# A change to a kernel

A Trainium2 kernel in raw Bass. Each change is traced through the code before it is run; then its result is given, and at the end why.

## The inputs

From the reference program:

~~~python
kernel_name = 'mk_adj_resnorm_d2_adj_r2_b4ab22'
_drawn_inputs = setup_inputs
def setup_inputs(seed: int=0):
    np.random.seed(seed)
    _w = jnp.asarray
    def _rec_inputs():
        import jax
        import jax.numpy as jnp
        _gk = jax.random.key(seed)
        x = -0.0002928 + 1 * jax.random.normal(jax.random.fold_in(_gk, 1), (8, 1024, 128), jnp.float32)
        _w = (1.0 + jnp.arange(1024, dtype=jnp.float32)) ** (-0.5)
        _w = _w / _w.mean()
        _pij = jnp.clip(0.00390625 * _w[:, None] * _w[None, :], 0.0, 1.0)
        _a = jax.random.uniform(jax.random.fold_in(_gk, 2), (1024, 1024)) < _pij
        adj = _a.astype(jnp.int32)
        return (x, adj)
    x, adj = _rec_inputs()
    def _L0_gnn_setup():
        import jax, jax.numpy as jnp
        import numpy as np
        NEG_BIG = -9000000000000000.0
        key = jax.random.key(seed)
        k1, k2, k3, k4 = jax.random.split(key, 4)
        bs, N, Fin, Fout = (8, 1024, 128, 128)
        x = jax.random.normal(k1, (bs, N, Fin), dtype=jnp.float32)
        adj = jax.random.randint(k2, (N, N), 0, 2, dtype=jnp.int32)
        W = jax.random.normal(k3, (Fin, Fout), dtype=jnp.float32) * (1.414 / np.sqrt(Fin))
        a = jax.random.normal(k4, (2 * Fout, 1), dtype=jnp.float32) * 0.1
        return {'x': x, 'adj': adj, 'W': W, 'a': a}
    _L0_gnn_all = _L0_gnn_setup()
    _L0_gnn_in = {k: v for k, v in _L0_gnn_all.items() if k in ('W', 'a')}
    del _L0_gnn_all
    def _L1_gnn_setup():
        import jax, jax.numpy as jnp
        import numpy as np
        ALPHA = 0.2
        EPS = 1e-06
        key = jax.random.key(seed)
        ks = jax.random.split(key, 8)
        B, N, D, H = (2, 1024, 128, 8)
        dh = D // H
        x = jax.random.normal(ks[0], (B, N, D), dtype=jnp.float32)
        adj = jax.random.randint(ks[1], (N, N), 0, 2, dtype=jnp.int32)
        adj = jnp.maximum(adj, jnp.eye(N, dtype=jnp.int32))
        p = jax.random.uniform(ks[2], (B, N, N), dtype=jnp.float32)
        prior = p / jnp.sum(p, axis=-1, keepdims=True)
        W = jax.random.normal(ks[3], (H, D, dh), dtype=jnp.float32) * (1.0 / np.sqrt(D))
        a_src = jax.random.normal(ks[4], (H, dh), dtype=jnp.float32) * (1.0 / np.sqrt(dh))
        a_dst = jax.random.normal(ks[5], (H, dh), dtype=jnp.float32) * (1.0 / np.sqrt(dh))
        beta_tilde = jnp.ones((), dtype=jnp.float32)
        W_out = jax.random.normal(ks[6], (D, D), dtype=jnp.float32) * (1.0 / np.sqrt(D))
        return {'x': x, 'adj': adj, 'prior': prior, 'W': W, 'a_src': a_src, 'a_dst': a_dst, 'beta_tilde': beta_tilde, 'W_out': W_out}
    _L1_gnn_all = _L1_gnn_setup()
    _L1_gnn_in = {k: v for k, v in _L1_gnn_all.items() if k in ('W', 'a_src', 'a_dst', 'beta_tilde', 'W_out')}
    del _L1_gnn_all
    return {'x': x, 'adj': adj, 'L0_gnn_W': _L0_gnn_in['W'], 'L0_gnn_a': _L0_gnn_in['a'], 'L1_gnn_W': _L1_gnn_in['W'], 'L1_gnn_a_src': _L1_gnn_in['a_src'], 'L1_gnn_a_dst': _L1_gnn_in['a_dst'], 'L1_gnn_beta_tilde': _L1_gnn_in['beta_tilde'], 'L1_gnn_W_out': _L1_gnn_in['W_out']}
def setup_inputs(seed=0):
    import zlib
    import numpy as np
    out = dict(_drawn_inputs(seed))
    spreads = {}
    factors = {}
    for name, (base, spread) in spreads.items():
        noise = np.random.default_rng([zlib.crc32(name.encode()), seed]).standard_normal(out[name].shape)
        drawn = base * np.exp(spread * noise) if base else spread * noise
        out[name] = jnp.asarray(drawn.astype(out[name].dtype))
    for name, factor in factors.items():
        out[name] = (out[name] * factor).astype(out[name].dtype)
    return out
~~~

## The kernel

This version passes the check below. Parts that the changes do not touch are left out, as marked.

~~~python
import concourse.bass as bass
from concourse import mybir
from contextlib import ExitStack
F32 = mybir.dt.float32
BF16 = mybir.dt.bfloat16
U8 = mybir.dt.uint8
FP8 = mybir.dt.float8e4
I32 = mybir.dt.int32
ALU = mybir.AluOpType
ACT = mybir.ActivationFunctionType
AX = mybir.AxisListType
RMAX = bass.bass_isa.ReduceOp.max
P = 128
BS, N, D, H = 8, 1024, 128, 8
NT = N // P
DH = D // H
NH = BS * H
KW = DH + 1
VW = 2 * KW
SLOPE = 0.2
LN_EPS = 1e-5
LOG_EPS = 1e-6
STEEP = 2.0 ** 60
EDGE_SHIFT = 5
EDGE_BYTE = 1 << EDGE_SHIFT
EDGE = 0.125
AC = (5, 7, 5, 5, 5, 7, 5, 6)
NC = 4
ACT_X1T, ACT_PROJ = 2, 5
DVE_NORM, DVE_PROJ = 2, 5
DVE_FINISH1, DVE_NORM1 = 5, 7
PE_X1T = 3
class Links:
    def __init__(self, eng, sem, per):
        self.eng, self.sem, self.per = eng, sem, per
    def begin(self, b):
        self.b, self.k = b, 0
    def link(self, ins):
        self.k += 1
        ins.then_inc(self.sem, 1)
        self.eng.wait_ge(self.sem, self.b * self.per + self.k)
    def end(self):
        assert self.k == self.per, (self.k, self.per)
def gnn_kernel(nc, x, adj, w0, a0, w1, a_src, a_dst, beta, w_out, out):
    ctx = ExitStack()
    with ctx:
        def sb(name, shape, dt=F32, where=ctx):
            return where.enter_context(nc.sbuf_tensor(name, shape, dt))
        def sem(name):
            return ctx.enter_context(nc.semaphore(name))
        x1_dram = nc.dram_tensor("x1_scratch", (BS, N, D), F32, kind="Internal").ap()
        es_dram = nc.dram_tensor("es_scratch", (NH, N), F32, kind="Internal").ap()
# ... lines 53 to 59 left out
        Wa1 = sb("Wa1", [P, P])
        W1 = sb("W1", [P, D + 2 * H])
        WoT = sb("WoT", [P, D])
        xp = sb("xp", [P, NT, BS * D])
        edes = sb("edes", [P, NT, 2, NH])
        csum3 = sb("csum3", [P, NH, VW, 3], BF16)
        csr = sb("csr", [1, D])
        crow0 = [sb(f"crow0{q}", [P, 3, D + 1], BF16) for q in range(2)]
        BD = sb("BD", [P, NT, NH, 2])
        R1 = sb("R1", [P, NT, NH])
        cmps = sb("cmps", [P, NH, 2, NT])
        cmph = [sb(f"cmph{q}", [P, 2, NT]) for q in range(4)]
        edp = sb("edp", [P, NT, NH])
        esm = sb("esm", [P, NT, NH])
        Dexp = sb("Dexp", [P, NT, NH])
        m64 = sb("m64", [P, NH])
        M64 = sb("M64", [P, NH])
        lp = sb("lp", [P, 1])
        tiny = sb("tiny", [P, 8])
        stats = sb("stats", [P, NT, 6])
# ... lines 80 to 82 left out
        lneps = sb("lneps", [P, NT])
# ... lines 84 to 86 left out
        idle = sb("idle", [P, 1])
        idle_v = sb("idle_v", [P, 1])
        L0 = ExitStack()
        Pt = [sb(f"Pt{q}", [P, NT, N], F32, L0) for q in range(2)]
        xin = [sb(f"xin{q}", [P, NT, D], F32, L0) for q in range(2)]
        xres0 = [sb(f"xres0{q}", [P, NT, D], F32, L0) for q in range(2)]
        hA = [sb(f"hA{q}", [P, NT, D + 1], F32, L0) for q in range(2)]
        x1b = sb("x1b", [P, NT, D], F32, L0)
        xT = sb("xT", [P, N], F32, L0)
        Rb = sb("Rb", [P, N], F32, L0)
        hp = [sb(f"hp{q}", [P, NT, D], F32, L0) for q in range(2)]
        et = sb("et", [P, NT, D], F32, L0)
        es_row = sb("es_row", [H, N], F32, L0)
        csx = [sb(f"csx_{q}", [P, 1], F32, L0) for q in range(2)]
# ... lines 101 to 116 left out
        C = [sb(f"C{q}", [P, NT, N], U8) for q in range(2)]
        srow = [sb(f"srow{q}", [P, N]) for q in range(4)]
        Hm = [sb(f"Hm{q}", [P, NT, N], FP8) for q in range(2)]
        V = [sb(f"V{q}", [P, NT, VW, 3]) for q in range(4)]
        sb("pad", [P, (2 * N * NT - 4 * 3 * VW * NT * 4) // 4])
        C += [sb(f"C{q}", [P, NT, N], U8) for q in range(2, NC)]
        xres = sb("xres", [P, NT, D])
        hT = sb("hT", [P, N])
        Sb = sb("Sb", [P, NT, H, VW])
        hc = sb("hc", [P, NT, D])
        yout = sb("yout", [P, NT, D])
        XT = ctx.enter_context(nc.psum_tensor("XT", [P, 1024], F32))
        HH = ctx.enter_context(nc.psum_tensor("HH", [P, 3, 512], F32))
        OUT = ctx.enter_context(nc.psum_tensor("OUT", [P, 3, 512], F32))
        cs0_ps = HH[0:1, 2, 258:386]
        cs1_ps = HH[0:1, 2, 300:428]
        acc = [HH[:, 0:2, :], OUT[:, 0:2, :]]
        TP = XT
        OPb = [HH[:, 2, :], OUT[:, 2, :]]
        def third(t, w):
            return [(t[:, 0:2, 0:3 * w].rearrange("p k (t w) -> p k t w", w=w), 0, 6),
                    (t[:, 2, 0:2 * w].rearrange("p (t w) -> p t w", w=w), 6, 8)]
        adj_ld = [sem(f"adj_ld{s}") for s in range(4)]
        w_ld, const_ok = sem("w_ld"), sem("const_ok")
        gi_ok, gT_ps, gt_ok, gtn_ok = sem("gi_ok"), sem("gT_ps"), sem("gt_ok"), sem("gtn_ok")
        deg_ps, empty_ok = sem("deg_ps"), sem("empty_ok")
        wT_ps, wT_ok, wa_ps, w_ok = sem("wT_ps"), sem("wT_ok"), sem("wa_ps"), sem("w_ok")
# ... lines 144 to 149 left out
        relu_ok, P_ok, out_ps, out_rd, min_ok, elu_ok = [sem(n) for n in
            ("relu_ok", "P_ok", "out_ps", "out_rd", "min_ok", "elu_ok")]
        rs_ok, rs1_ok = sem("rs_ok"), sem("rs1_ok")
        mv_ok, x1_ok, x1_st, x1T_ps, x1T_ok = [sem(n) for n in
            ("mv_ok", "x1_ok", "x1_st", "x1T_ps", "x1T_ok")]
        xp_ps, xp_ok, ed_ok, es_ps, es_ok, es_st = [sem(n) for n in
            ("xp_ps", "xp_ok", "ed_ok", "es_ps", "es_ok", "es_st")]
        f_lnk, m_lnk, n_lnk, p_lnk, pf_lnk, pm_lnk = [sem(n) for n in
            ("f_lnk", "m_lnk", "n_lnk", "p_lnk", "pf_lnk", "pm_lnk")]
        pad_ok, cmp_ok = sem("pad_ok"), sem("cmp_ok")
        ed_mx, ed_gmx, edp_ok, bexp_ok, head_ok, z_lnk = [sem(n) for n in
            ("ed_mx", "ed_gmx", "edp_ok", "bexp_ok", "head_ok", "z_lnk")]
        srow_ld = [sem(f"srow_ld{q}") for q in range(4)]
        V_ok, v_lnk, ccmp_a, ccmp_v, hm_ok, hd_ps, red_ok = [sem(n) for n in
            ("V_ok", "v_lnk", "ccmp_a", "ccmp_v", "hm_ok", "hd_ps", "red_ok")]
        hc_ok, hT_ps, hT_ok, op_ps, op_rd, y_ok, y_st, xres_ld = [sem(n) for n in
            ("hc_ok", "hT_ps", "hT_ok", "op_ps", "op_rd", "y_ok", "y_st", "xres_ld")]
        k_lnk, t_lnk, mv1_ok, pt_lnk = [sem(n) for n in ("k_lnk", "t_lnk", "mv1_ok", "pt_lnk")]
        x_t = x.rearrange("b (t p) d -> b p t d", p=P)
        x1_t = x1_dram.rearrange("b (t p) d -> b p t d", p=P)
        out_t = out.rearrange("b (t p) d -> b p t d", p=P)
        adj_t = adj.rearrange("(t p) j -> t p j", p=P)
        N_W = 8
        def l0_steps(eng, body):
            body(0, 0, 0)
            body(1, 1, 0)
            with eng.Fori(0, (BS - 4) // 2) as t:
                body(t * 2 + 2, 0, t + 1)
                body(t * 2 + 3, 1, t + 1)
            body(BS - 2, 0, BS // 2 - 1)
            body(BS - 1, 1, BS // 2 - 1)
        def is_first(b):
            return isinstance(b, int) and b == 0
        def before(b, n):
            return isinstance(b, int) and b < n
        def is_last(b):
            return isinstance(b, int) and b == BS - 1
        block = ctx.enter_context(nc.Block())
        @block.sync
        def _(sp):
# ... lines 190 to 213 left out
            def store_es(b):
                sp.wait_ge(es_ok, b + 1)
                sp.dma_start(es_dram[bass.ds(b * H, H), :], es_row[:]).then_inc(es_st, 16)
            def store_x1(b):
                sp.wait_ge(x1_ok, b + 1)
                sp.dma_start(x1_t[bass.ds(b, 1)].rearrange("o p t d -> (o p) t d")
                             if not isinstance(b, int) else x1_t[b], x1b[:]).then_inc(x1_st, 16)
            def step(b, q):
                if not (isinstance(b, int) and b >= BS - 2):
                    load_in(b, q)
                if not before(b, 2):
                    store_es(b - 2)
                if not is_first(b):
                    store_x1(b - 1)
                    if not is_last(b):
                        load_res(b - 1, 1 - q)
# ... lines 230 to 232 left out
                step(t * 2 + 2, 0)
                step(t * 2 + 3, 1)
            step(BS - 2, 0)
            step(BS - 1, 1)
            sp.wait_ge(es_st, 16)
            sp.wait_ge(cmp_ok, 1)
            sp.wait_ge(out_ps, BS - 1)
            def load_row(b, h):
                n = b * H + h
                if not (isinstance(b, int) and n < 4):
                    sp.wait_ge(ccmp_a, n - 3)
                    sp.wait_ge(ccmp_v, n - 3)
                sp.dma_start(srow[h % 4][:], es_dram[bass.ds(n, 1), :].rearrange("o n -> (o n)")
                             .partition_broadcast(P)).then_inc(srow_ld[h % 4], 16)
                sp.dma_start(cmph[h % 4][:].rearrange("p k t -> p (k t)"),
                             cmps[:, bass.ds(n, 1), :, :].rearrange("p o k t -> p (o k t)")).then_inc(srow_ld[h % 4], 16)
            for h in range(4):
                load_row(0, h)
            store_es(6)
            store_x1(7)
            store_es(7)
            for h in range(4, H):
                load_row(0, h)
            sp.wait_ge(es_st, 16 * BS)
            with sp.Fori(1, BS) as b:
                for h in range(H):
                    load_row(b, h)
        @block.gpsimd
        def _(pool):
            pool.memset(ident[:], 0.0).then_inc(set_lnk, 1)
            pool.wait_ge(set_lnk, 1)
# ... lines 264 to 275 left out
            for q in range(2):
                pool.memset(crow0[q][0:1, 0, D:D + 1], float(N))
                pool.memset(hA[q][:, :, D:D + 1], 1.0)
            pool.memset(emptyb[:], 0.0).then_inc(pad_ok, 1)
            pf = Links(pool, pf_lnk, 1)
            pm = Links(pool, pm_lnk, 1)
            def front(b):
                pf.begin(b)
                pool.wait_ge(mx_ok, b + 1)
                if not is_first(b):
                    pool.wait_ge(R_ok, b)
                pool.tensor_tensor(idle[:], lneps[:, 0:1], lneps[:, 0:1], ALU.add)
                pf.link(pool.partition_all_reduce(smax[:, 1:2], smax[:, 0:1], P, RMAX))
                pool.tensor_tensor(smax[:, 2:3], smax[:, 1:2], rslope[:], ALU.mult).then_inc(gmx_ok, 1)
                pf.end()
            def rsqrt(links, b, ready, done):
                links.begin(b)
                pool.wait_ge(ready, b + 1)
                links.link(pool.tensor_tensor(rstd_e[:], mv[:, :, 1], lneps[:], ALU.add))
                pool.tensor_tensor(rstd[:], rstd_e[:], mhalf[:], ALU.pow).then_inc(done, 1)
                links.end()
            front(0)
            pool.memset(csum3[:], 0.0).then_inc(set_lnk, 1)
            pool.wait_ge(set_lnk, 5)
            pool.memset(csum3[0:1, :, VW - 1, 0], float(N)).then_inc(pad_ok, 1)
            def step(b, q, _):
                if not is_last(b):
                    front(b + 1)
                if not is_first(b):
                    rsqrt(pm, b - 1, mv_ok, rs_ok)
            l0_steps(pool, step)
            rsqrt(pm, BS - 1, mv_ok, rs_ok)
            pool.wait_ge(ed_mx, 1)
            pool.partition_all_reduce(M64[:], m64[:], P, RMAX).then_inc(ed_gmx, 1)
            pool.wait_ge(head_ok, 1)
            vl = Links(pool, v_lnk, 2)
            def values(b, h):
                n = b * H + h
                vl.begin(n)
                if not (isinstance(b, int) and n < 4):
                    pool.wait_ge(hd_ps, n - 3)
                v = V[h % 4]
                bdn = BD[:, :, bass.ds(n, 1), :].rearrange("p t o k -> p t (o k)")
                f0 = bass.ds(b * D + h * DH, DH)
                vk = v[:, :, :, 0].rearrange("p t (k f) -> p t k f", k=2)
                for k in range(2):
                    pool.tensor_tensor(vk[:, :, k, 0:DH], xp[:, :, f0],
                                       bdn[:, :, k:k + 1].to_broadcast([P, NT, DH]), ALU.mult)
                vl.link(pool.tensor_copy(vk[:, :, :, DH:KW].rearrange("p t k o -> p t (k o)"), bdn))
                hi = v[:].bitcast(BF16).rearrange("p t f (k u) -> p (t f) k u", u=2)[:, :, :, 1]
                w = v[:].rearrange("p t f k -> p (t f) k")
                vl.link(pool.tensor_tensor(w[:, :, 1], w[:, :, 0], hi[:, :, 0], ALU.subtract))
                pool.tensor_tensor(w[:, :, 2], w[:, :, 1], hi[:, :, 1], ALU.subtract).then_inc(V_ok, 1)
                vl.end()
            pt = Links(pool, pt_lnk, 1)
            def l1_batch(b):
                for h in range(H):
                    values(b, h)
                    if h == H - 1 and not is_first(b):
                        rsqrt(pt, b - 1, mv1_ok, rs1_ok)
            l1_batch(0)
            with pool.Fori(1, BS) as b:
# ... lines 338 to 340 left out
        def _(act):
# ... lines 342 to 352 left out
            def negate_mask(t0, t1):
                a.activation(GtN[:, t0:t1, :], Gt[:, t0:t1, :], ACT.Copy, scale=-1.0, saturate=False)\
                 .then_inc(gtn_ok, 1)
            bdl = Links(act, bd_lnk, 3)
            def copy_xT(b, q):
                act.wait_ge(xT_ps, b + 1)
                a.activation(xT[:], XT[:], ACT.Copy, accum_out=csx[q][:]).then_inc(xT_ok, 1)
# ... lines 360 to 377 left out
            def scores(b, q, between):
                act.wait_ge(R_ok, b + 1)
                if not (isinstance(b, int) and b < 2):
                    act.wait_ge(out_ps, b - 1)
                for c in range(NT):
                    a.activation(Pt[q][:, c, :], Rb[:], ACT.Relu, scale=bd[q][:, c:c + 1],
                                 bias=bd[q][:, 2 * NT + c:2 * NT + c + 1]).then_inc(relu_ok, 1)
                    if between and c in between:
                        between[c]()
            def copy_x1T(b):
                act.wait_ge(x1T_ps, b + 1)
                a.activation(xT[:], XT[:], ACT.Copy, accum_out=csx1[:]).then_inc(x1T_ok, 1)
            def copy_proj(b):
                act.wait_ge(ed_ok, b + 1)
                for v, t0, t1 in third(HH, D + 2 * H):
                    o = xp[:, t0:t1, bass.ds(b * D, D)]
                    last = a.activation(o if t0 else o.rearrange("p (k t) d -> p k t d", k=2),
                                        v[..., 0:D], ACT.Copy)
                last.then_inc(xp_ok, 1)
                act.wait_ge(es_ps, b + 1)
                if not is_first(b):
                    act.wait_ge(es_st, b * 16)
                a.activation(es_row[:], XT[0:H, :], ACT.Copy).then_inc(es_ok, 1)
            def elu(b):
                act.wait_ge(min_ok, b + 1)
                a.activation(et[:], et[:], ACT.Exp).then_inc(elu_ok, 1)
            def step(b, q, _):
                if not is_last(b):
                    front(b + 1, 1 - q)
                between = {}
                if not before(b, 2):
                    between[ACT_X1T] = lambda: copy_x1T(b - 2)
                    between[ACT_PROJ] = lambda: copy_proj(b - 2)
                if is_last(b):
                    elu(b - 1)
                    for c in sorted(between):
                        between[c]()
                else:
                    scores(b + 1, 1 - q, between)
                if not (isinstance(b, int) and b >= BS - 2):
                    copy_xT(b + 2, q)
            copy_xT(0, 0)
            front(0, 0)
            scores(0, 0, None)
            copy_xT(1, 1)
            act.wait_ge(gt_ok, NT)
            act.wait_ge(w_ok, 1)
            act.wait_ge(gT_ps, NT)
            l0_steps(act, step)
            def compare(b, h):
                n = b * H + h
                act.wait_ge(srow_ld[h % 4], (b * 2 + h // 4 + 1) * 32)
                if not (isinstance(b, int) and n < NC):
                    act.wait_ge(hm_ok, n - NC + 1)
                for c in range(AC[h]):
                    last = a.activation(C[h % NC][:, c, :], srow[h % 4][:], ACT.Sigmoid, scale=STEEP,
                                        bias=cmph[h % 4][:, 0, c:c + 1])
                last.then_inc(ccmp_a, 1)
            for k in range(2):
                compare(0, k)
                negate_mask(k * 4, k * 4 + 4)
            copy_x1T(BS - 2)
            copy_proj(BS - 2)
            elu(BS - 1)
            copy_x1T(BS - 1)
            copy_proj(BS - 1)
            act.wait_ge(edp_ok, 1)
            a.activation(BD[:, :, :, 0], edp[:], ACT.Exp, bias=lp[:])
            a.activation(Dexp[:], edp[:], ACT.Exp, scale=SLOPE, bias=lp[:])
            a.activation(R1[:], esm[:], ACT.Exp, scale=1.0 - SLOPE).then_inc(bexp_ok, 1)
            def copy_hT(b):
                act.wait_ge(hT_ps, b + 1)
                a.activation(hT[:], TP[:], ACT.Copy).then_inc(hT_ok, 1)
            def store_y(b):
                act.wait_ge(y_ok, b + 1)
                act.dma_start(out_t[b] if isinstance(b, int) else
                              out_t[bass.ds(b, 1)].rearrange("o p t d -> (o p) t d"), yout[:]).then_inc(y_st, 16)
            def load_res(b):
                act.dma_start(xres[:], x1_t[b] if isinstance(b, int) else
                              x1_t[bass.ds(b, 1)].rearrange("o p t d -> (o p) t d")).then_inc(xres_ld, 16)
            def l1_batch(b):
                for h in range(2 if is_first(b) else 0, H):
                    compare(b, h)
                    if h == 3 and not is_first(b):
                        if not before(b, 2):
                            store_y(b - 2)
                        load_res(b - 1)
                    if h == 5 and not is_first(b):
                        copy_hT(b - 1)
# ... lines 467 to 477 left out
        def _(dve):
# ... lines 479 to 543 left out
            def scores(b, q, between):
                for c in range(NT):
                    if between and c in between:
                        between[c]()
                    dve.wait_ge(relu_ok, b * NT + c + 1)
                    v.scalar_tensor_tensor(Pt[q][:, c, :], Pt[q][:, c, :], bd[q][:, NT + c:NT + c + 1],
                                           Gt[:, c, :].bitcast(U8), ALU.add, ALU.mult).then_inc(P_ok, 1)
# ... lines 551 to 579 left out
            def finish(b, q, half):
                nl.begin(b)
                dve.wait_ge(xr0_ld[q], (half + 1) * 16)
                nl.link(v.scalar_tensor_tensor(hp[q][:], hp[q][:], 0.0, xres0[q][:], ALU.max, ALU.add))
                dve.wait_ge(elu_ok, b + 1)
                nl.link(v.scalar_tensor_tensor(hp[q][:], et[:], -1.0, hp[q][:], ALU.add, ALU.add))
                layernorm_stats(nl, hp[q], mv_ok)
                nl.end()
# ... lines 588 to 592 left out
            def normalise(b, q):
                dve.wait_ge(rs_ok, b + 1)
                if not is_first(b):
                    dve.wait_ge(x1_st, b * 16)
                    dve.wait_ge(x1T_ps, b)
                layernorm_scale(x1b, hp[q]).then_inc(x1_ok, 1)
            def proj(b):
# ... lines 600 to 609 left out
                three_parts(pl, cs1_ps.rearrange("o (h f) -> o h f", h=H),
                            csr[:].rearrange("o (h f) -> o h f", h=H), *c3).then_inc(ed_ok, 1)
                edn = edes[:, :, 0, bass.ds(b * H, H)].rearrange("p t e -> p e t")
                v.tensor_scalar(cmps[:, bass.ds(b * H, H), 0, :], edn, STEEP, None, ALU.mult)
                v.tensor_scalar(cmps[:, bass.ds(b * H, H), 1, :], edn, -1.0, None, ALU.mult).then_inc(cmp_ok, 1)
                pl.end()
            def step(b, q, half):
                if not is_last(b):
                    front(b + 1, 1 - q)
                if not is_first(b):
                    finish(b - 1, 1 - q, half + q - 1)
                between = {}
                if not before(b, 2):
                    between[DVE_PROJ] = lambda: proj(b - 2)
                if not is_first(b):
                    between[DVE_NORM] = lambda: normalise(b - 1, 1 - q)
                if is_last(b):
                    for c in sorted(between, reverse=True):
                        between[c]()
                    compare(0, 0)
                    compare(0, 1)
                else:
                    scores(b + 1, 1 - q, between)
                divide(b, q)
            def compare(b, h):
                n = b * H + h
                dve.wait_ge(srow_ld[h % 4], (b * 2 + h // 4 + 1) * 32)
                if not (isinstance(b, int) and n < NC):
                    dve.wait_ge(hm_ok, n - NC + 1)
                for c in range(AC[h], NT):
                    last = v.tensor_scalar(C[h % NC][:, c, :], srow[h % 4][:], cmph[h % 4][:, 1, c:c + 1], None,
                                           ALU.is_gt)
                last.then_inc(ccmp_v, 1)
            front(0, 0)
            mask_all()
            dve.wait_ge(gt_ok, NT)
            scores(0, 0, {4: empty_rows})
            l0_steps(dve, step)
            proj(BS - 2)
            finish(BS - 1, 1, BS // 2 - 1)
            normalise(BS - 1, 1)
            proj(BS - 1)
            dve.wait_ge(cmp_ok, BS)
            v.tensor_reduce(m64[:], edes[:, :, 0, :].rearrange("p t e -> p e t"), AX.X, ALU.max).then_inc(ed_mx, 1)
            dve.wait_ge(ed_gmx, 1)
            mb = M64[:].unsqueeze(1).to_broadcast([P, NT, NH])
            v.tensor_tensor(edp[:], edes[:, :, 0, :], mb, ALU.subtract)
            v.tensor_tensor(esm[:], edes[:, :, 1, :], mb, ALU.add).then_inc(edp_ok, 1)
            dve.wait_ge(bexp_ok, 1)
            dve.wait_ge(out_ps, BS)
            v.tensor_scalar(BD[:, :, :, 1], Dexp[:], -1.0, None, ALU.mult).then_inc(head_ok, 1)
            kl = Links(dve, k_lnk, 3)
            tl = Links(dve, t_lnk, 1)
            def mask(b, h):
                n = b * H + h
                dve.wait_ge(ccmp_a, n + 1)
                dve.wait_ge(ccmp_v, n + 1)
                if not (isinstance(b, int) and n < 2):
                    dve.wait_ge(hd_ps, n - 1)
                v.scalar_tensor_tensor(Hm[h % 2][:].rearrange("p t n -> p (t n)").bitcast(I32),
                                       C[h % NC][:].rearrange("p t n -> p (t n)").bitcast(I32), EDGE_SHIFT,
                                       Gt[:].rearrange("p t n -> p (t n)").bitcast(I32),
                                       ALU.logical_shift_left, ALU.bitwise_and).then_inc(hm_ok, 1)
            def parts(b, h):
                n = b * H + h
                dve.wait_ge(hd_ps, n + 1)
                if h == 0 and not is_first(b):
                    dve.wait_ge(hc_ok, b)
                v.tensor_reduce(Sb[:, :, h, :].rearrange("p (k t) c -> p k t c", k=2),
                                acc[h % 2][:, :, 0:4 * VW * 3].rearrange("p k (t c s) -> p k t c s", s=3, c=VW),
                                AX.X, ALU.add).then_inc(red_ok, 1)
# ... lines 681 to 709 left out
            def l1_batch(b):
                for h in range(1, H + 1):
# ... lines 712 to 718 left out
                    elif not is_first(b):
                        parts(b - 1, H - 1)
                    mask(bb, hh)
                    if not is_first(b):
                        if h == 1:
                            combine(b - 1)
                        if h == DVE_FINISH1:
                            finish1(b - 1)
                        if h == DVE_NORM1:
                            normalise1(b - 1)
            mask(0, 0)
            dve.wait_ge(x1_st, 16 * BS)
            l1_batch(0)
            with dve.Fori(1, BS - 1) as b:
                l1_batch(b)
# ... lines 734 to 740 left out
        def _(pe):
# ... lines 742 to 806 left out
                              xT[:, k * 512:(k + 1) * 512], start=True, stop=True)
                last.then_inc(es_ps, 1)
            def step(b, q, half):
                if not is_last(b):
                    front(b + 1, 1 - q)
                products(b, q, 0, PE_X1T)
                if not before(b, 2):
# ... lines 814 to 839 left out
            pe.wait_ge(empty_ok, 1)
            transpose_x(1, 1, 0)
            l0_steps(pe, step)
            for b in (BS - 2, BS - 1):
                transpose_x1(b, BS)
                proj(b)
            pe.wait_ge(head_ok, 1)
            pe.wait_ge(es_ok, BS)
            pe.wait_ge(xp_ok, BS)
            pe.wait_ge(out_rd, BS)
            pe.wait_ge(gtn_ok, 2)
            def head(b, h):
# ... lines 852 to 881 left out
                last.then_inc(op_ps, 1)
            def l1_batch(b):
                for h in range(1, H):
                    head(b, h)
                    if not is_first(b):
                        if h == 1:
                            transposes(b - 1)
                        if h == 3:
# ... lines 890 to 899 left out
_INS = ['x', 'adj', 'L0_gnn_W', 'L0_gnn_a', 'L1_gnn_W', 'L1_gnn_a_src', 'L1_gnn_a_dst', 'L1_gnn_beta_tilde',
        'L1_gnn_W_out']
def kernel(**inputs):
# ... lines 903 to 908 left out
    for name in _INS:
# ... lines 910 to 913 left out
        args.append(nc.dram_tensor(f"in_{name}_dram", a.shape, _mybir.dt.from_np(a.dtype), kind="ExternalInput").ap())
    out = nc.dram_tensor("out_0_dram", (BS, N, D), F32, kind="ExternalOutput").ap()
# ... lines 916 to 919 left out
~~~

## The check

Each version is built for the chip and then run in the instruction-level simulator with its race detector on. The run must end, and the outputs must be finite and agree with the reference within bounds. A version can fail by a data race, a semaphore race, a deadlock, NaN or inf, wrong values, a read of memory that it has not written, or a refusal by the build. The simulator fills memory that was never written with NaN and refuses most reads of bytes that still belong to an earlier tile.

## Change 1, to the kernel above

~~~diff
--- before.py
+++ after.py
@@ -28,7 +28,9 @@
 NC = 4
 ACT_X1T, ACT_PROJ = 2, 5
 DVE_NORM, DVE_PROJ = 2, 5
+T_FINISH, T_TABLES, T_X1T = 2, 3, 4
 DVE_FINISH1, DVE_NORM1 = 5, 7
+PE_LAST = 5
 PE_X1T = 3
 class Links:
     def __init__(self, eng, sem, per):
@@ -60,7 +62,7 @@
         Wa1 = sb("Wa1", [P, P])
         W1 = sb("W1", [P, D + 2 * H])
         WoT = sb("WoT", [P, D])
-        xp = sb("xp", [P, NT, BS * D])
+        xp = sb("xp", [P, NT, NH, KW])
         edes = sb("edes", [P, NT, 2, NH])
         csum3 = sb("csum3", [P, NH, VW, 3], BF16)
         csr = sb("csr", [1, D])
@@ -69,11 +71,11 @@
         R1 = sb("R1", [P, NT, NH])
         cmps = sb("cmps", [P, NH, 2, NT])
         cmph = [sb(f"cmph{q}", [P, 2, NT]) for q in range(4)]
-        edp = sb("edp", [P, NT, NH])
-        esm = sb("esm", [P, NT, NH])
-        Dexp = sb("Dexp", [P, NT, NH])
-        m64 = sb("m64", [P, NH])
-        M64 = sb("M64", [P, NH])
+        edp = sb("edp", [P, NT, H])
+        esm = sb("esm", [P, NT, H])
+        Dexp = sb("Dexp", [P, NT, H])
+        m8 = sb("m8", [P, H])
+        M8 = sb("M8", [P, H])
         lp = sb("lp", [P, 1])
         tiny = sb("tiny", [P, 8])
         stats = sb("stats", [P, NT, 6])
@@ -89,12 +91,14 @@
         L0 = ExitStack()
         Pt = [sb(f"Pt{q}", [P, NT, N], F32, L0) for q in range(2)]
         xin = [sb(f"xin{q}", [P, NT, D], F32, L0) for q in range(2)]
-        xres0 = [sb(f"xres0{q}", [P, NT, D], F32, L0) for q in range(2)]
+        Rb = sb("Rb", [P, N], F32, L0)
         hA = [sb(f"hA{q}", [P, NT, D + 1], F32, L0) for q in range(2)]
+        xres0 = [sb("xres00", [P, NT, D], F32, L0)]
+        hp = [sb("hp0", [P, NT, D], F32, L0)]
+        xres0 += [sb("xres01", [P, NT, D], F32, L0)]
+        hp += [sb("hp1", [P, NT, D], F32, L0)]
         x1b = sb("x1b", [P, NT, D], F32, L0)
         xT = sb("xT", [P, N], F32, L0)
-        Rb = sb("Rb", [P, N], F32, L0)
-        hp = [sb(f"hp{q}", [P, NT, D], F32, L0) for q in range(2)]
         et = sb("et", [P, NT, D], F32, L0)
         es_row = sb("es_row", [H, N], F32, L0)
         csx = [sb(f"csx_{q}", [P, 1], F32, L0) for q in range(2)]
@@ -117,12 +121,11 @@
         C = [sb(f"C{q}", [P, NT, N], U8) for q in range(2)]
         srow = [sb(f"srow{q}", [P, N]) for q in range(4)]
         Hm = [sb(f"Hm{q}", [P, NT, N], FP8) for q in range(2)]
+        C += [sb(f"C{q}", [P, NT, N], U8) for q in range(2, NC)]
         V = [sb(f"V{q}", [P, NT, VW, 3]) for q in range(4)]
-        sb("pad", [P, (2 * N * NT - 4 * 3 * VW * NT * 4) // 4])
-        C += [sb(f"C{q}", [P, NT, N], U8) for q in range(2, NC)]
+        Sb = sb("Sb", [P, NT, H, VW])
         xres = sb("xres", [P, NT, D])
         hT = sb("hT", [P, N])
-        Sb = sb("Sb", [P, NT, H, VW])
         hc = sb("hc", [P, NT, D])
         yout = sb("yout", [P, NT, D])
         XT = ctx.enter_context(nc.psum_tensor("XT", [P, 1024], F32))
@@ -130,7 +133,7 @@
         OUT = ctx.enter_context(nc.psum_tensor("OUT", [P, 3, 512], F32))
         cs0_ps = HH[0:1, 2, 258:386]
         cs1_ps = HH[0:1, 2, 300:428]
-        acc = [HH[:, 0:2, :], OUT[:, 0:2, :]]
+        acc = [OUT[:, 0:2, :], HH[:, 0:2, :]]
         TP = XT
         OPb = [HH[:, 2, :], OUT[:, 2, :]]
         def third(t, w):
@@ -157,9 +160,10 @@
         f_lnk, m_lnk, n_lnk, p_lnk, pf_lnk, pm_lnk = [sem(n) for n in
             ("f_lnk", "m_lnk", "n_lnk", "p_lnk", "pf_lnk", "pm_lnk")]
         pad_ok, cmp_ok = sem("pad_ok"), sem("cmp_ok")
-        ed_mx, ed_gmx, edp_ok, bexp_ok, head_ok, z_lnk = [sem(n) for n in
-            ("ed_mx", "ed_gmx", "edp_ok", "bexp_ok", "head_ok", "z_lnk")]
+        ed_mx, ed_gmx, edp_ok, d_lnk, bexp_ok, z_lnk = [sem(n) for n in
+            ("ed_mx", "ed_gmx", "edp_ok", "d_lnk", "bexp_ok", "z_lnk")]
         srow_ld = [sem(f"srow_ld{q}") for q in range(4)]
+        vm_ok = sem("vm_ok")
         V_ok, v_lnk, ccmp_a, ccmp_v, hm_ok, hd_ps, red_ok = [sem(n) for n in
             ("V_ok", "v_lnk", "ccmp_a", "ccmp_v", "hm_ok", "hd_ps", "red_ok")]
         hc_ok, hT_ps, hT_ok, op_ps, op_rd, y_ok, y_st, xres_ld = [sem(n) for n in
@@ -233,10 +237,6 @@
                 step(t * 2 + 2, 0)
                 step(t * 2 + 3, 1)
             step(BS - 2, 0)
-            step(BS - 1, 1)
-            sp.wait_ge(es_st, 16)
-            sp.wait_ge(cmp_ok, 1)
-            sp.wait_ge(out_ps, BS - 1)
             def load_row(b, h):
                 n = b * H + h
                 if not (isinstance(b, int) and n < 4):
@@ -246,17 +246,23 @@
                              .partition_broadcast(P)).then_inc(srow_ld[h % 4], 16)
                 sp.dma_start(cmph[h % 4][:].rearrange("p k t -> p (k t)"),
                              cmps[:, bass.ds(n, 1), :, :].rearrange("p o k t -> p (o k t)")).then_inc(srow_ld[h % 4], 16)
+            sp.wait_ge(es_st, 16)
+            sp.wait_ge(cmp_ok, 1)
+            sp.wait_ge(out_ps, BS - 1)
             for h in range(4):
                 load_row(0, h)
-            store_es(6)
-            store_x1(7)
-            store_es(7)
+            store_es(BS - 3)
+            store_x1(BS - 2)
+            store_es(BS - 2)
             for h in range(4, H):
                 load_row(0, h)
-            sp.wait_ge(es_st, 16 * BS)
-            with sp.Fori(1, BS) as b:
+            sp.wait_ge(es_st, 16 * (BS - 1))
+            with sp.Fori(1, BS - 1) as b:
                 for h in range(H):
                     load_row(b, h)
+            sp.wait_ge(es_st, 16 * BS)
+            for h in range(H):
+                load_row(BS - 1, h)
         @block.gpsimd
         def _(pool):
             pool.memset(ident[:], 0.0).then_inc(set_lnk, 1)
@@ -276,6 +282,7 @@
             for q in range(2):
                 pool.memset(crow0[q][0:1, 0, D:D + 1], float(N))
                 pool.memset(hA[q][:, :, D:D + 1], 1.0)
+            pool.memset(xp[:, :, :, DH:KW], 1.0)
             pool.memset(emptyb[:], 0.0).then_inc(pad_ok, 1)
             pf = Links(pool, pf_lnk, 1)
             pm = Links(pool, pm_lnk, 1)
@@ -298,30 +305,28 @@
             pool.memset(csum3[:], 0.0).then_inc(set_lnk, 1)
             pool.wait_ge(set_lnk, 5)
             pool.memset(csum3[0:1, :, VW - 1, 0], float(N)).then_inc(pad_ok, 1)
+            def table_max(b):
+                pool.wait_ge(ed_mx, b + 1)
+                if not is_first(b):
+                    pool.wait_ge(edp_ok, b)
+                pool.tensor_tensor(idle[:], lneps[:, 0:1], lneps[:, 0:1], ALU.add)
+                pool.partition_all_reduce(M8[:], m8[:], P, RMAX).then_inc(ed_gmx, 1)
             def step(b, q, _):
                 if not is_last(b):
                     front(b + 1)
+                if is_last(b):
+                    table_max(b - 2)
                 if not is_first(b):
                     rsqrt(pm, b - 1, mv_ok, rs_ok)
+                if not before(b, 2) and not is_last(b):
+                    table_max(b - 2)
             l0_steps(pool, step)
-            rsqrt(pm, BS - 1, mv_ok, rs_ok)
-            pool.wait_ge(ed_mx, 1)
-            pool.partition_all_reduce(M64[:], m64[:], P, RMAX).then_inc(ed_gmx, 1)
-            pool.wait_ge(head_ok, 1)
-            vl = Links(pool, v_lnk, 2)
-            def values(b, h):
+            vl = Links(pool, v_lnk, 1)
+            def split_values(b, h):
                 n = b * H + h
                 vl.begin(n)
-                if not (isinstance(b, int) and n < 4):
-                    pool.wait_ge(hd_ps, n - 3)
+                pool.wait_ge(vm_ok, n + 1)
                 v = V[h % 4]
-                bdn = BD[:, :, bass.ds(n, 1), :].rearrange("p t o k -> p t (o k)")
-                f0 = bass.ds(b * D + h * DH, DH)
-                vk = v[:, :, :, 0].rearrange("p t (k f) -> p t k f", k=2)
-                for k in range(2):
-                    pool.tensor_tensor(vk[:, :, k, 0:DH], xp[:, :, f0],
-                                       bdn[:, :, k:k + 1].to_broadcast([P, NT, DH]), ALU.mult)
-                vl.link(pool.tensor_copy(vk[:, :, :, DH:KW].rearrange("p t k o -> p t (k o)"), bdn))
                 hi = v[:].bitcast(BF16).rearrange("p t f (k u) -> p (t f) k u", u=2)[:, :, :, 1]
                 w = v[:].rearrange("p t f k -> p (t f) k")
                 vl.link(pool.tensor_tensor(w[:, :, 1], w[:, :, 0], hi[:, :, 0], ALU.subtract))
@@ -330,8 +335,15 @@
             pt = Links(pool, pt_lnk, 1)
             def l1_batch(b):
                 for h in range(H):
-                    values(b, h)
-                    if h == H - 1 and not is_first(b):
+                    split_values(b, h)
+                    if is_first(b):
+                        if h == T_FINISH:
+                            rsqrt(pm, BS - 1, mv_ok, rs_ok)
+                        if h == T_TABLES:
+                            table_max(BS - 2)
+                        if h == H - 1:
+                            table_max(BS - 1)
+                    elif h == H - 1:
                         rsqrt(pt, b - 1, mv1_ok, rs1_ok)
             l1_batch(0)
             with pool.Fori(1, BS) as b:
@@ -389,10 +401,11 @@
                 a.activation(xT[:], XT[:], ACT.Copy, accum_out=csx1[:]).then_inc(x1T_ok, 1)
             def copy_proj(b):
                 act.wait_ge(ed_ok, b + 1)
-                for v, t0, t1 in third(HH, D + 2 * H):
-                    o = xp[:, t0:t1, bass.ds(b * D, D)]
-                    last = a.activation(o if t0 else o.rearrange("p (k t) d -> p k t d", k=2),
-                                        v[..., 0:D], ACT.Copy)
+                for t in range(0, NT, 3):
+                    w = min(3, NT - t)
+                    last = a.activation(xp[:, t:t + w, bass.ds(b * H, H), 0:DH],
+                                        HH[:, t // 3, 0:w * (D + 2 * H)].rearrange("p (t w) -> p t w", t=w)[:, :, 0:D]
+                                        .rearrange("p t (h f) -> p t h f", h=H), ACT.Copy)
                 last.then_inc(xp_ok, 1)
                 act.wait_ge(es_ps, b + 1)
                 if not is_first(b):
@@ -401,29 +414,6 @@
             def elu(b):
                 act.wait_ge(min_ok, b + 1)
                 a.activation(et[:], et[:], ACT.Exp).then_inc(elu_ok, 1)
-            def step(b, q, _):
-                if not is_last(b):
-                    front(b + 1, 1 - q)
-                between = {}
-                if not before(b, 2):
-                    between[ACT_X1T] = lambda: copy_x1T(b - 2)
-                    between[ACT_PROJ] = lambda: copy_proj(b - 2)
-                if is_last(b):
-                    elu(b - 1)
-                    for c in sorted(between):
-                        between[c]()
-                else:
-                    scores(b + 1, 1 - q, between)
-                if not (isinstance(b, int) and b >= BS - 2):
-                    copy_xT(b + 2, q)
-            copy_xT(0, 0)
-            front(0, 0)
-            scores(0, 0, None)
-            copy_xT(1, 1)
-            act.wait_ge(gt_ok, NT)
-            act.wait_ge(w_ok, 1)
-            act.wait_ge(gT_ps, NT)
-            l0_steps(act, step)
             def compare(b, h):
                 n = b * H + h
                 act.wait_ge(srow_ld[h % 4], (b * 2 + h // 4 + 1) * 32)
@@ -433,18 +423,48 @@
                     last = a.activation(C[h % NC][:, c, :], srow[h % 4][:], ACT.Sigmoid, scale=STEEP,
                                         bias=cmph[h % 4][:, 0, c:c + 1])
                 last.then_inc(ccmp_a, 1)
-            for k in range(2):
-                compare(0, k)
-                negate_mask(k * 4, k * 4 + 4)
-            copy_x1T(BS - 2)
-            copy_proj(BS - 2)
-            elu(BS - 1)
-            copy_x1T(BS - 1)
-            copy_proj(BS - 1)
-            act.wait_ge(edp_ok, 1)
-            a.activation(BD[:, :, :, 0], edp[:], ACT.Exp, bias=lp[:])
-            a.activation(Dexp[:], edp[:], ACT.Exp, scale=SLOPE, bias=lp[:])
-            a.activation(R1[:], esm[:], ACT.Exp, scale=1.0 - SLOPE).then_inc(bexp_ok, 1)
+            dl = Links(act, d_lnk, 1)
+            def tables(b):
+                dl.begin(b)
+                act.wait_ge(edp_ok, b + 1)
+                bh = bass.ds(b * H, H)
+                dl.link(a.activation(Dexp[:], edp[:], ACT.Exp, scale=SLOPE, bias=lp[:]))
+                a.activation(BD[:, :, bh, 0], edp[:], ACT.Exp, bias=lp[:])
+                a.activation(BD[:, :, bh, 1], Dexp[:], ACT.Copy, scale=-1.0)
+                a.activation(R1[:, :, bh], esm[:], ACT.Exp, scale=1.0 - SLOPE).then_inc(bexp_ok, 1)
+                dl.end()
+            def step(b, q, _):
+                if is_last(b):
+                    copy_x1T(b - 2)
+                    elu(b - 1)
+                    copy_proj(b - 2)
+                    tables(b - 2)
+                    compare(0, 0)
+                    copy_x1T(b - 1)
+                    compare(0, 1)
+                    copy_proj(b - 1)
+                    return
+                front(b + 1, 1 - q)
+                between = {}
+                if not before(b, 2):
+                    between[ACT_X1T] = lambda: copy_x1T(b - 2)
+                    between[ACT_PROJ] = lambda: copy_proj(b - 2)
+                scores(b + 1, 1 - q, between)
+                if before(b, 2):
+                    negate_mask(b * 4, b * 4 + 4)
+                if not (isinstance(b, int) and b >= BS - 2):
+                    copy_xT(b + 2, q)
+                if not before(b, 2):
+                    tables(b - 2)
+            copy_xT(0, 0)
+            front(0, 0)
+            scores(0, 0, None)
+            copy_xT(1, 1)
+            act.wait_ge(gt_ok, NT)
+            act.wait_ge(w_ok, 1)
+            act.wait_ge(gT_ps, NT)
+            l0_steps(act, step)
+            act.wait_ge(out_ps, BS)
             def copy_hT(b):
                 act.wait_ge(hT_ps, b + 1)
                 a.activation(hT[:], TP[:], ACT.Copy).then_inc(hT_ok, 1)
@@ -458,6 +478,20 @@
             def l1_batch(b):
                 for h in range(2 if is_first(b) else 0, H):
                     compare(b, h)
+                    if is_first(b):
+                        if h == T_FINISH:
+                            elu(BS - 1)
+                        if h == T_TABLES:
+                            tables(BS - 2)
+                        if h == T_X1T:
+                            copy_x1T(BS - 1)
+                            act.dma_start(x1_t[BS - 1], x1b[:]).then_inc(x1_st, 16)
+                        if h == H - 1:
+                            copy_proj(BS - 1)
+                            act.wait_ge(es_ok, BS)
+                            act.dma_start(es_dram[(BS - 1) * H:BS * H, :], es_row[:]).then_inc(es_st, 16)
+                    if isinstance(b, int) and b == 1 and h == 2:
+                        tables(BS - 1)
                     if h == 3 and not is_first(b):
                         if not before(b, 2):
                             store_y(b - 2)
@@ -610,12 +644,38 @@
                 three_parts(pl, cs1_ps.rearrange("o (h f) -> o h f", h=H),
                             csr[:].rearrange("o (h f) -> o h f", h=H), *c3).then_inc(ed_ok, 1)
                 edn = edes[:, :, 0, bass.ds(b * H, H)].rearrange("p t e -> p e t")
-                v.tensor_scalar(cmps[:, bass.ds(b * H, H), 0, :], edn, STEEP, None, ALU.mult)
+                if not is_first(b):
+                    dve.wait_ge(ed_gmx, b)
+                v.tensor_copy(idle_v[:], lneps[:, 0:1])
+                v.tensor_reduce(m8[:], edn, AX.X, ALU.max).then_inc(ed_mx, 1)
+                v.tensor_scalar(
+cmps[:, bass.ds(b * H, H), 0, :], edn, STEEP, None, ALU.mult)
                 v.tensor_scalar(cmps[:, bass.ds(b * H, H), 1, :], edn, -1.0, None, ALU.mult).then_inc(cmp_ok, 1)
                 pl.end()
+            def tables(b):
+                dve.wait_ge(ed_gmx, b + 1)
+                if not is_first(b):
+                    dve.wait_ge(bexp_ok, b)
+                bh = bass.ds(b * H, H)
+                mb = M8[:].unsqueeze(1).to_broadcast([P, NT, H])
+                v.tensor_tensor(edp[:], edes[:, :, 0, bh], mb, ALU.subtract)
+                v.tensor_tensor(esm[:], edes[:, :, 1, bh], mb, ALU.add).then_inc(edp_ok, 1)
             def step(b, q, half):
-                if not is_last(b):
-                    front(b + 1, 1 - q)
+                if is_last(b):
+                    finish(b - 1, 1 - q, half + q - 1)
+                    proj(b - 2)
+                    normalise(b - 1, 1 - q)
+                    tables(b - 2)
+                    compare(0, 0)
+                    compare(0, 1)
+                    values(0, 0)
+                    values(0, 1)
+                    proj(b - 1)
+                    dve.wait_ge(out_ps, BS)
+                    mask(0, 0)
+                    divide(b, q)
+                    return
+                front(b + 1, 1 - q)
                 if not is_first(b):
                     finish(b - 1, 1 - q, half + q - 1)
                 between = {}
@@ -623,13 +683,9 @@
                     between[DVE_PROJ] = lambda: proj(b - 2)
                 if not is_first(b):
                     between[DVE_NORM] = lambda: normalise(b - 1, 1 - q)
-                if is_last(b):
-                    for c in sorted(between, reverse=True):
-                        between[c]()
-                    compare(0, 0)
-                    compare(0, 1)
-                else:
-                    scores(b + 1, 1 - q, between)
+                scores(b + 1, 1 - q, between)
+                if not before(b, 2):
+                    tables(b - 2)
                 divide(b, q)
             def compare(b, h):
                 n = b * H + h
@@ -640,26 +696,20 @@
                     last = v.tensor_scalar(C[h % NC][:, c, :], srow[h % 4][:], cmph[h % 4][:, 1, c:c + 1], None,
                                            ALU.is_gt)
                 last.then_inc(ccmp_v, 1)
-            front(0, 0)
-            mask_all()
-            dve.wait_ge(gt_ok, NT)
-            scores(0, 0, {4: empty_rows})
-            l0_steps(dve, step)
-            proj(BS - 2)
-            finish(BS - 1, 1, BS // 2 - 1)
-            normalise(BS - 1, 1)
-            proj(BS - 1)
-            dve.wait_ge(cmp_ok, BS)
-            v.tensor_reduce(m64[:], edes[:, :, 0, :].rearrange("p t e -> p e t"), AX.X, ALU.max).then_inc(ed_mx, 1)
-            dve.wait_ge(ed_gmx, 1)
-            mb = M64[:].unsqueeze(1).to_broadcast([P, NT, NH])
-            v.tensor_tensor(edp[:], edes[:, :, 0, :], mb, ALU.subtract)
-            v.tensor_tensor(esm[:], edes[:, :, 1, :], mb, ALU.add).then_inc(edp_ok, 1)
-            dve.wait_ge(bexp_ok, 1)
-            dve.wait_ge(out_ps, BS)
-            v.tensor_scalar(BD[:, :, :, 1], Dexp[:], -1.0, None, ALU.mult).then_inc(head_ok, 1)
-            kl = Links(dve, k_lnk, 3)
-            tl = Links(dve, t_lnk, 1)
+            def values(b, h):
+                n = b * H + h
+                if is_first(b) and h == 0:
+                    dve.wait_ge(xp_ok, 1)
+                    dve.wait_ge(bexp_ok, 1)
+                if h == 0 and not is_first(b):
+                    dve.wait_ge(xp_ok, b + 1)
+                    dve.wait_ge(bexp_ok, b + 1)
+                if not (isinstance(b, int) and n < 4):
+                    dve.wait_ge(hd_ps, n - 3)
+                v.tensor_tensor(V[h % 4][:, :, :, 0].rearrange("p t (k f) -> p t k f", k=2),
+                                xp[:, :, bass.ds(n, 1), :].to_broadcast([P, NT, 2, KW]),
+                                BD[:, :, bass.ds(n, 1), :].rearrange("p t o k -> p t (o k)").unsqueeze(3)
+                                .to_broadcast([P, NT, 2, KW]), ALU.mult).then_inc(vm_ok, 1)
             def mask(b, h):
                 n = b * H + h
                 dve.wait_ge(ccmp_a, n + 1)
@@ -670,6 +720,13 @@
                                        C[h % NC][:].rearrange("p t n -> p (t n)").bitcast(I32), EDGE_SHIFT,
                                        Gt[:].rearrange("p t n -> p (t n)").bitcast(I32),
                                        ALU.logical_shift_left, ALU.bitwise_and).then_inc(hm_ok, 1)
+            front(0, 0)
+            mask_all()
+            dve.wait_ge(gt_ok, NT)
+            scores(0, 0, {4: empty_rows})
+            l0_steps(dve, step)
+            kl = Links(dve, k_lnk, 3)
+            tl = Links(dve, t_lnk, 1)
             def parts(b, h):
                 n = b * H + h
                 dve.wait_ge(hd_ps, n + 1)
@@ -719,6 +776,18 @@
                     elif not is_first(b):
                         parts(b - 1, H - 1)
                     mask(bb, hh)
+                    if not (is_last(b) and h + 2 >= H):
+                        values(*((b, h + 2) if h + 2 < H else (b + 1, h + 2 - H)))
+                    if is_first(b):
+                        if h == T_FINISH:
+                            finish(BS - 1, 1, BS // 2 - 1)
+                        if h == T_TABLES:
+                            normalise(BS - 1, 1)
+                            tables(BS - 2)
+                        if h == H - 1:
+                            proj(BS - 1)
+                        if h == H:
+                            tables(BS - 1)
                     if not is_first(b):
                         if h == 1:
                             combine(b - 1)
@@ -726,8 +795,7 @@
                             finish1(b - 1)
                         if h == DVE_NORM1:
                             normalise1(b - 1)
-            mask(0, 0)
-            dve.wait_ge(x1_st, 16 * BS)
+            values(0, 2)
             l1_batch(0)
             with dve.Fori(1, BS - 1) as b:
                 l1_batch(b)
@@ -807,6 +875,16 @@
                               xT[:, k * 512:(k + 1) * 512], start=True, stop=True)
                 last.then_inc(es_ps, 1)
             def step(b, q, half):
+                if is_last(b):
+                    transpose_x1(b - 2, BS)
+                    products(b, q, 0, 1)
+                    proj(b - 2)
+                    products(b, q, 1, PE_LAST)
+                    transpose_x1(b - 1, BS)
+                    products(b, q, PE_LAST, NT - 1)
+                    proj(b - 1)
+                    products(b, q, NT - 1, NT)
+                    return
                 if not is_last(b):
                     front(b + 1, 1 - q)
                 products(b, q, 0, PE_X1T)
@@ -840,12 +918,6 @@
             pe.wait_ge(empty_ok, 1)
             transpose_x(1, 1, 0)
             l0_steps(pe, step)
-            for b in (BS - 2, BS - 1):
-                transpose_x1(b, BS)
-                proj(b)
-            pe.wait_ge(head_ok, 1)
-            pe.wait_ge(es_ok, BS)
-            pe.wait_ge(xp_ok, BS)
             pe.wait_ge(out_rd, BS)
             pe.wait_ge(gtn_ok, 2)
             def head(b, h):
@@ -882,7 +954,19 @@
                 last.then_inc(op_ps, 1)
             def l1_batch(b):
                 for h in range(1, H):
+                    if is_first(b) and h == 1:
+                        pe.wait_ge(ed_ok, BS - 1)
+                        pe.wait_ge(xp_ok, BS - 1)
                     head(b, h)
+                    if is_first(b):
+                        if h == T_X1T:
+                            transpose_x1(BS - 1, BS)
+                        if h == H - 2:
+                            pe.wait_ge(red_ok, H - 2)
+                            proj(BS - 1)
+                            pe.wait_ge(ed_ok, BS)
+                            pe.wait_ge(xp_ok, BS)
+                            pe.wait_ge(es_ok, BS)
                     if not is_first(b):
                         if h == 1:
                             transposes(b - 1)
~~~

### Trace

1. Hunks in diff order.
   - Constants `T_FINISH, T_TABLES, T_X1T = 2, 3, 4` and `PE_LAST = 5` are added.
   - `xp` becomes [P, NT, NH, KW]. `edp`, `esm`, `Dexp` shrink to one batch, and `m8`, `M8` replace `m64`, `M64`.
   - The L0 order changes (Rb, hA, xres0 and hp interleaved). In L1, C2/C3 move before V, `pad` goes and Sb moves.
   - The `acc` banks are swapped. Semaphores `d_lnk` and `vm_ok` are new, and `head_ok` goes.
   - SP: step 7 is dropped, and the last x1 and es stores move to ACT.
   - Pool: a ones column in `xp`, `table_max`, `split_values`.
   - ACT: `copy_proj` runs per bank, `tables`, a new step 7, batch-7 work inside L1 batch 0.
   - DVE: `m8`, `tables`, `values`, a new step 7. `dve.wait_ge(x1_st, 16 * BS)` is removed.
   - PE: a new step 7, `proj(7)` inside L1 batch 0, head waits replaced.

2. Addresses, in bytes from the start of Pt0. The old `pad` made V + pad 16384 bytes, so old C2 began exactly at 65536, the end of Pt1; this agrees with L1 starting at Pt0.
   - L0: Pt0 0, Pt1 32768, xin0 65536, xin1 69632, Rb 73728, hA0 77824, hA1 81952, xres00 86080, hp0 90176, xres01 94272, hp1 98368, x1b 102464 to 106560, then xT.
   - L1: C0/C1 0, srow 16384, Hm 32768, C2/C3 49152, V 65536 (4 × 3264), Sb 78592, xres 87296, hT 91392, hc 95488, yout 99584 to 103680.
   - So yout covers the first 1216 bytes of x1b. Other persistent sizes change by +2048 −5376 −448, which is a net decrease.

3. Is Pt overwritten too early? srow and C0/C1 lie in Pt0 (batch 6), and SP first has `sp.wait_ge(out_ps, BS - 1)`. Hm, C2 and C3 lie in Pt1 (batch 7). DVE waits `out_ps, BS` before `mask(0, 0)`, and ACT waits the same before `compare(0, 2)`. Closed by those waits.

4. V0 and V1 replace xin, whose batches have already passed through scores. V2 reaches Rb, last read by `scores(7)`, whose `relu_ok` DVE has waited for. V3 and Sb reach hA after `out_ps` 8. xres and hT replace hp0, xres00 and xres01, read by DVE finish and normalise before the chains that lead to those writes.

5. Is `values` legal and complete? The output is [P, 8, 2, 17] with element steps 102, 51 and 3, and each operand has three free dims. Pool's `memset(xp[:, :, :, DH:KW], 1.0)` supplies the factor one, so the product gives BD where the old copy did. For n=0 it waits `xp_ok` 1 and `bexp_ok` 1; for n=8 it waits 2 and 2, and `hd_ps` 5. Pool waits `vm_ok` n+1. `split_values` has one link, which matches `Links(pool, v_lnk, 1)`.

6. Single-buffered tables: `proj(b)` waits `ed_gmx` b before rewriting m8. Pool waits `edp_ok` b before rewriting M8. DVE waits `bexp_ok` b before edp and esm. Dexp is linked before BD plane 1 reads it. With the first register trip b−2 = 0 the waits are for 0 and pass. The shift by a batch maximum enters BD, Dexp and R1 consistently.

7. Does step 7 deadlock? Pool `table_max(5)` needs `ed_mx` 6 from DVE `proj(5)`, then `rsqrt(6)` feeds `normalise(6)`. ACT `compare(0,0)` needs `out_ps` 7. PE `transpose_x1(6)` and `proj(6)` come before its last product, and DVE waits `out_ps` 8 only after its own `proj(6)`. No cycle appears in printed lines; the waits inside PE `proj`, `products` and the transposes are left out.

8. L1 batch 0: ACT `elu(7)` follows `compare(0,2)`. DVE `normalise(7)` follows Pool's rsqrt at h=2. PE transposes x1(7) after head 4, and ACT takes `copy_x1T(7)` at h=4. PE `proj(7)` waits `red_ok` 6, so heads 1, 3 and 5 in HH have been read; head 7 then waits `ed_ok`, `xp_ok` and `es_ok` 8. `table_max(7)` waits `ed_mx` 8 and frees DVE `tables(7)`. ACT's `tables(7)` needs b == 1 as an int; the ACT loop is left out, though `before(b, 2)` fits a peeled trip.

9. es scratch: ACT copies es(7) only after `es_st` 112, so its store cannot satisfy SP's wait for 112. Rows of batch 7 wait for 128. For cmps, `load_row(7, 0)` waits `ccmp_v` 53, after `proj(7)` on DVE. Both close.

10. x1 scratch. `normalise(7)` has `dve.wait_ge(x1_st, b * 16)`, that is 112: stores 0 to 6 only. The eighth store is now `act.dma_start(x1_t[BS - 1], x1b[:]).then_inc(x1_st, 16)` at h=4. Who waits for 128? The old line `dve.wait_ge(x1_st, 16 * BS)` did, and the diff removes it. No added line on any engine waits for that value.

11. What depends on it? First, the L1 finish and normalisation of batch 0 (`finish1(0)` at h=5 and `normalise1(0)` at h=7, b=1) write yout, whose last 1216 bytes are x1b, the source of that DMA. `store_y` reads yout after `y_ok`, so DVE writes it in the left-out part. PE's read of x1b is ordered through `x1T_ps` and ACT, but the DMA's read is not. Second, `load_res` for batch 7 reads `x1_t[7]` on the ACT queue with no wait of its own.

12. Could the queue close it? `load_res(0)` is issued after the store on the same queue, and finish1 presumably waits `xres_ld`. The Trainium skill's DMA page says completion is not FIFO per issuing engine, and that a DMA reading what an earlier one wrote needs the earlier one's completion semaphore even on the same queue. SP itself waits `es_st` before reading rows its own queue stored. A wait inside the left-out finish1, normalise1 or ACT tail would close it; none is visible.

13. The other orders close. What remains is the eighth x1 store, whose completion nothing printed awaits before yout overwrites part of x1b and before x1 of batch 7 is read back. Actual timing leaves the store ample time, so the numbers would probably be right; a race detector should report the missing order. The forecast is a data race, with the left-out lines as the main doubt.

Verdict before the run: it fails with a data race (chance of passing: 35 in 100).

### Result

The version passed the check.

## Why change 1 passed

A near version failed with a data race:

~~~text
RaceCondition: Single-core race (core 0)
WRITE(Hm0) without proper synchronization with prior op READ(Pt1) which is PE instruction #1063, but this WRITE is only synchronized with PE instructions through #1060.
Prior Instruction I-3614 :  PE Matmult out=[dt.float32@OUT_set+1153:[[1536, 128], [1, 129]]] in=[dt.float32@hA1_set:[[1032, 128], [1, 129]], dt.float32@Pt1_set+896:[[8192, 128], [1, 128]]] start_tensor_calc=True stop_tensor_calc=False tile_size=(128, 128) tile_position=(0, 0) 
[cut]
~~~

From that version to this one:

~~~diff
--- before.py
+++ after.py
@@ -465,4 +465,5 @@
             act.wait_ge(gT_ps, NT)
             l0_steps(act, step)
+            act.wait_ge(out_ps, BS)
             def copy_hT(b):
                 act.wait_ge(hT_ps, b + 1)
@@ -490,5 +491,6 @@
                             act.wait_ge(es_ok, BS)
                             act.dma_start(es_dram[(BS - 1) * H:BS * H, :], es_row[:]).then_inc(es_st, 16)
-                            tables(BS - 1)
+                    if isinstance(b, int) and b == 1 and h == 2:
+                        tables(BS - 1)
                     if h == 3 and not is_first(b):
                         if not before(b, 2):
@@ -670,4 +672,5 @@
                     values(0, 1)
                     proj(b - 1)
+                    dve.wait_ge(out_ps, BS)
                     mask(0, 0)
                     divide(b, q)
~~~

The new step 7 on DVE moves `mask(0, 0)` ahead of `divide(b, q)`, into the time when PE is still forming batch 7's products. By the printed shapes, `Hm0` starts 32768 bytes into the L1 area, exactly where `Pt1` starts, and covers its first 8192 bytes. `Pt1` holds batch 7's scores.

The near version's message reports WRITE(Hm0) against READ(Pt1) by PE instruction #1063, with synchronisation only through #1060. That matmul reads `Pt1_set+896`, the last 128 of row 0's 1024 columns, so bytes 3584 to 4095 lie inside `Hm0`. The part of the message that is shown does not name the writing instruction. Of the printed writers of `Hm[0]`, only `mask(0, 0)` fits: the next one, `mask(0, 2)`, first waits for `hd_ps` 1, which comes from PE's L1 heads, after all of batch 7's products.

This version puts `dve.wait_ge(out_ps, BS)` directly before `mask(0, 0)`. Before the change, the same wait stood after `l0_steps` and ahead of `mask(0, 0)`. `act.wait_ge(out_ps, BS)` orders ACT's first write of C2, also inside `Pt1`; no message concerns that pair. The third difference moves ACT's `tables(BS - 1)` to `b == 1`; that function touches neither `Hm0` nor `Pt1`.

The deciding rule comes from the message: a write on one engine needs synchronisation past another engine's last read of those bytes.

On a chip. No chip run of this version is shown, and a pass in the simulator leaves that open.

The trace in hindsight. Steps 11 to 13 went wrong. They took the removed `dve.wait_ge(x1_st, 16 * BS)` as leaving the eighth x1 store unawaited, and applied "not FIFO per issuing engine" without its condition. The Trainium skill's DMA page illustrates that warning with a k=1 DMA behind a k=16 one. It also says a semaphore increment lands only after every earlier write from its SDMA engine. The eighth store and `load_res(0)` are both ACT DMAs over 128 partitions, so k is 16 for each, and a full `xres_ld` covers the store. Step 12's own remark that a wait inside `finish1` would close the order was right.

Printed order then helps: `finish1(b - 1)` at h=5 precedes `normalise1(b - 1)` at h=7, and in `l1_batch` `store_y(b - 2)`, which waits `y_ok`, precedes `load_res(b - 1)`. That `finish1` waits `xres_ld` is not printed, so how the checker orders this pair is likely, not shown. The passing run reports no such fault.

Step 3 named the real protection correctly. Step 4 omits that Sb reaches `xres00` and that hc and yout reach `hp1`; no fault follows.

To carry over. When a first write is moved earlier into memory shared by two phases, compute the byte overlap and find the wait for the last read of the old buffer. Before calling a removed DMA wait a race, check whether a later DMA on the same queue and the same engines has a full completion count that covers it.
